# Zeroing of the scatter accumulator split into chunked DMAs interleaved with the edge loads on the sync queue

A Trainium2 kernel in raw Bass, reviewed for correctness before it was run.

## The reference

~~~python
import numpy as np
import jax
import jax.numpy as jnp
def _softmax(x, axis=-1):
    return jax.nn.softmax(x, axis=axis)
def _gelu(x):
    return jax.nn.gelu(x, approximate=True)
def _silu(x):
    return jax.nn.silu(x)
def _sigmoid(x):
    return jax.nn.sigmoid(x)
def _layernorm(x, axis=-1, eps=1e-05):
    m = jnp.mean(x, axis=axis, keepdims=True)
    v = jnp.var(x, axis=axis, keepdims=True)
    return (x - m) / jnp.sqrt(v + eps)
def _scatter_add(tgt, idx, src, axis=0):
    return tgt.at[idx].add(src)
def _segment_sum(src, seg, n):
    return jax.ops.segment_sum(src, seg, n)
kernel_name = 'mk_gnn_resnorm_d1_gnn_r32_82b123'
def setup_inputs(seed: int=0):
    np.random.seed(seed)
    _w = jnp.asarray
    def _rec_inputs():
        import jax
        import jax.numpy as jnp
        _gk = jax.random.key(seed)
        x = -1.686e-05 + 1 * jax.random.normal(jax.random.fold_in(_gk, 1), (50000, 160), jnp.float32)
        src = jax.random.randint(jax.random.fold_in(_gk, 2), (50000,), 0, 50000, jnp.int32)
        dst = jnp.minimum((50000 * jax.random.uniform(jax.random.fold_in(_gk, 3), (50000,)) ** 2.0).astype(jnp.int32), 49999)
        _o = jnp.argsort(dst, stable=True)
        src = src[_o]
        dst = dst[_o]
        edge_attr_4 = -0.000107899 + 1.00008 * jax.random.normal(jax.random.fold_in(_gk, 12), (50000, 4), jnp.float32)
        edge_attr_8 = 0.000398945 + 1.00003 * jax.random.normal(jax.random.fold_in(_gk, 13), (50000, 8), jnp.float32)
        node_vec1 = jax.random.uniform(jax.random.fold_in(_gk, 14), (50000, 1), jnp.float32, 0.0, 1)
        return (x, src, dst, edge_attr_4, edge_attr_8, node_vec1)
    x, src, dst, edge_attr_4, edge_attr_8, node_vec1 = _rec_inputs()
    def _L0_gnn_setup():
        import jax, jax.numpy as jnp
        import numpy as np
        INV3 = 1.0 / np.sqrt(3.0)
        def _fctp(x_s, x_v, attr, w0, w1):
            s = x_s @ w0 * (1.0 / np.sqrt(x_s.shape[-1])) * attr
            v = jnp.einsum('nud,uw->nwd', x_v, w1) * (1.0 / np.sqrt(x_v.shape[-2])) * attr[..., None]
            return (s, v)
        key = jax.random.key(seed)
        ks = jax.random.split(key, 16)
        N, E = (50000, 25000)
        inp = {'node_input': jax.random.normal(ks[0], (N, 160), jnp.float32), 'node_attr': jnp.ones((N, 1), jnp.float32), 'edge_attr': jax.random.normal(ks[1], (E, 4), jnp.float32), 'edge_scalars': jax.random.normal(ks[2], (E, 8), jnp.float32), 'sc_w0': jax.random.normal(ks[3], (64, 64), jnp.float32), 'sc_w1': jax.random.normal(ks[4], (32, 32), jnp.float32), 'lin1_w0': jax.random.normal(ks[5], (64, 64), jnp.float32), 'lin1_w1': jax.random.normal(ks[6], (32, 32), jnp.float32), 'fc_w1': jax.random.normal(ks[7], (8, 64), jnp.float32), 'fc_w2': jax.random.normal(ks[8], (64, 192), jnp.float32), 'lin2_w0': jax.random.normal(ks[9], (96, 64), jnp.float32), 'lin2_w1': jax.random.normal(ks[10], (96, 32), jnp.float32), 'lin3_w': jax.random.normal(ks[11], (96, 1), jnp.float32), 'edge_src': jax.random.randint(ks[12], (E,), 0, N), 'edge_dst': jax.random.randint(ks[13], (E,), 0, N), 'num_neighbors': 16}
        return inp
    _L0_gnn_all = _L0_gnn_setup()
    _L0_gnn_in = {k: v for k, v in _L0_gnn_all.items() if k in ('sc_w0', 'sc_w1', 'lin1_w0', 'lin1_w1', 'fc_w1', 'fc_w2', 'lin2_w0', 'lin2_w1', 'lin3_w')}
    del _L0_gnn_all
    return {'x': x, 'src': src, 'dst': dst, 'edge_attr_4': edge_attr_4, 'edge_attr_8': edge_attr_8, 'node_vec1': node_vec1, 'L0_gnn_sc_w0': _L0_gnn_in['sc_w0'], 'L0_gnn_sc_w1': _L0_gnn_in['sc_w1'], 'L0_gnn_lin1_w0': _L0_gnn_in['lin1_w0'], 'L0_gnn_lin1_w1': _L0_gnn_in['lin1_w1'], 'L0_gnn_fc_w1': _L0_gnn_in['fc_w1'], 'L0_gnn_fc_w2': _L0_gnn_in['fc_w2'], 'L0_gnn_lin2_w0': _L0_gnn_in['lin2_w0'], 'L0_gnn_lin2_w1': _L0_gnn_in['lin2_w1'], 'L0_gnn_lin3_w': _L0_gnn_in['lin3_w']}
def reference(x, src, dst, edge_attr_4, edge_attr_8, node_vec1, L0_gnn_sc_w0, L0_gnn_sc_w1, L0_gnn_lin1_w0, L0_gnn_lin1_w1, L0_gnn_fc_w1, L0_gnn_fc_w2, L0_gnn_lin2_w0, L0_gnn_lin2_w1, L0_gnn_lin3_w):
    import jax
    import jax.numpy as jnp
    def _L0_gnn_ref(node_input, node_attr, edge_attr, edge_scalars, sc_w0, sc_w1, lin1_w0, lin1_w1, fc_w1, fc_w2, lin2_w0, lin2_w1, lin3_w, edge_src, edge_dst, num_neighbors):
        import jax, jax.numpy as jnp
        import numpy as np
        INV3 = 1.0 / np.sqrt(3.0)
        def _fctp(x_s, x_v, attr, w0, w1):
            s = x_s @ w0 * (1.0 / np.sqrt(x_s.shape[-1])) * attr
            v = jnp.einsum('nud,uw->nwd', x_v, w1) * (1.0 / np.sqrt(x_v.shape[-2])) * attr[..., None]
            return (s, v)
        N = node_input.shape[0]
        h = jax.nn.silu(edge_scalars @ fc_w1 * (1.0 / np.sqrt(8.0)))
        weight = h @ fc_w2 * (1.0 / np.sqrt(64.0))
        xs, xv = (node_input[:, :64], node_input[:, 64:].reshape(N, 32, 3))
        sc_s, sc_v = _fctp(xs, xv, node_attr, sc_w0, sc_w1)
        f_s, f_v = _fctp(xs, xv, node_attr, lin1_w0, lin1_w1)
        gs = f_s[edge_src]
        gv = f_v[edge_src]
        ys, yv = (edge_attr[:, :1], edge_attr[:, 1:])
        w1_, w2_ = (weight[:, :64], weight[:, 64:128])
        w3_, w4_ = (weight[:, 128:160], weight[:, 160:192])
        m0a = gs * ys * w1_
        m0b = jnp.sum(gv * yv[:, None, :], -1) * INV3 * w4_
        m1a = gs[..., None] * yv[:, None, :] * w2_[..., None]
        m1b = gv * ys[..., None] * w3_[..., None]
        E = m0a.shape[0]
        edge_feat = jnp.concatenate([m0a, m0b, m1a.reshape(E, 192), m1b.reshape(E, 96)], -1)
        mid = jax.ops.segment_sum(edge_feat, edge_dst, num_segments=N)
        mid = mid / np.sqrt(float(num_neighbors))
        mid_s, mid_v = (mid[:, :96], mid[:, 96:].reshape(N, 96, 3))
        c_s, c_v = _fctp(mid_s, mid_v, node_attr, lin2_w0, lin2_w1)
        conv = jnp.concatenate([c_s, c_v.reshape(N, -1)], -1)
        scfeat = jnp.concatenate([sc_s, sc_v.reshape(N, -1)], -1)
        angle = 0.1 * (mid_s @ lin3_w) * (1.0 / np.sqrt(96.0)) * node_attr
        return jnp.cos(angle) * scfeat + jnp.sin(angle) * conv
    x = _layernorm(x + _L0_gnn_ref(x, node_vec1, edge_attr_4, edge_attr_8, L0_gnn_sc_w0, L0_gnn_sc_w1, L0_gnn_lin1_w0, L0_gnn_lin1_w1, L0_gnn_fc_w1, L0_gnn_fc_w2, L0_gnn_lin2_w0, L0_gnn_lin2_w1, L0_gnn_lin3_w, src, dst, 16), axis=-1)
    return x
_drawn_inputs = setup_inputs
def setup_inputs(seed=0):
    import zlib
    import numpy as np
    out = dict(_drawn_inputs(seed))
    spreads = {}
    factors = {'edge_attr_4': 8.0,
     'edge_attr_8': 8.0,
     'L0_gnn_lin1_w0': 8.0,
     'L0_gnn_lin1_w1': 8.0,
     'L0_gnn_fc_w1': 8.0,
     'L0_gnn_fc_w2': 8.0,
     'L0_gnn_lin2_w0': 8.0,
     'L0_gnn_lin2_w1': 8.0,
     'L0_gnn_lin3_w': 8.0}
    for name, (base, spread) in spreads.items():
        noise = np.random.default_rng([zlib.crc32(name.encode()), seed]).standard_normal(out[name].shape)
        drawn = base * np.exp(spread * noise) if base else spread * noise
        out[name] = jnp.asarray(drawn.astype(out[name].dtype))
    for name, factor in factors.items():
        out[name] = (out[name] * factor).astype(out[name].dtype)
    return out
~~~

## The kernel before

This version passed the check below.

~~~python
import concourse.bass as bass
from concourse import mybir
from contextlib import ExitStack
import math
import numpy as np
P = 128
NS, NV, MU = 64, 96, 32
ROW = NS + NV
ROWA = ROW + 1
NW = 2 * NS + 2 * MU
OUTW = ROWA + MU
G = 4
SPARE = 8
RING = 20
AHEAD = 20
CATCH_UP = 3
EPS = 1e-5
NEIGHBORS = 16.0
UNROLL = 4
class Step:
    def __init__(self, i, c):
        self.i, self.c = i, c
        self.n = c if i is None else i * UNROLL + c
    def __add__(self, d):
        return Step(self.i, self.c + d)
    def slot(self, slots=2):
        return self.c % slots
    def round(self, slots=2):
        return self.c // slots if self.i is None else self.i * (UNROLL // slots) + self.c // slots
    def within(self, count):
        return self.i is not None or 0 <= self.c < count
class Gather(Step):
    def __init__(self, i, each, c):
        self.i, self.each, self.c, self.n = i, each, c, i * each + c
    def __add__(self, d):
        return Gather(self.i, self.each, self.c + d)
    def round(self, slots=2):
        return self.i * (self.each // slots) + self.c // slots
def wait(eng, sem, count):
    if not isinstance(count, int) or count > 0:
        eng.wait_ge(sem, count)
def software_pipeline(eng, first, last, fill, drain, step):
    count = max(drain - fill + 1, 0) // UNROLL
    for k in range(first, fill):
        step(Step(None, k))
    if count:
        with eng.Fori(0, count, 1) as i:
            for u in range(UNROLL):
                step(Step(i, fill + u))
    for k in range(fill + UNROLL * count, last + 1):
        step(Step(None, k))
def gnn_program(nc, xa, x_last, src, dst, dst_rows, ea4, ea8t, fc_w1, fc_w2, lin1_s, lin1_v, lin2_a, lin2_b,
                sc_a, sc_b, ident, later, acc, out):
    fp32, i32 = mybir.dt.float32, mybir.dt.int32
    ALU, ACT = mybir.AluOpType, mybir.ActivationFunctionType
    NT = dst.shape[1]
    NPAIR = NT // 2
    NG = NT // G
    NODES = NT * P
    xa_g = xa.rearrange("(g p j) c -> g p (j c)", p=P, j=G)
    out_g = out.rearrange("(g p j) c -> g p (j c)", p=P, j=G)
    acc_g = acc[0:NODES, :].rearrange("(g p j) c -> g p (j c)", p=P, j=G)
    with ExitStack() as ctx:
        def sb(name, shape, dt=fp32):
            return ctx.enter_context(nc.sbuf_tensor(name, shape, dt))
        def ps(name):
            return ctx.enter_context(nc.psum_tensor(name, [P, 512], fp32))
        def sem(name):
            return ctx.enter_context(nc.semaphore(name))
        ident_sb = sb("ident_sb", [P, P])
        later_sb = sb("later_sb", [P, 2 * P])
        fc_w1_sb = sb("fc_w1_sb", [8, NS])
        fc_w2_sb = sb("fc_w2_sb", [P, NW])
        lin1_s_sb = sb("lin1_s_sb", [P, NS])
        lin1_v_sb = sb("lin1_v_sb", [NV, NV])
        lin2_a_sb = sb("lin2_a_sb", [P, NS + 1 + MU])
        lin2_b_sb = sb("lin2_b_sb", [P, OUTW])
        sc_a_sb = sb("sc_a_sb", [P, ROW])
        sc_b_sb = sb("sc_b_sb", [P, NS])
        half_pi = sb("half_pi", [P, 1])
        minus_half = sb("minus_half", [P, G])
        dst_i = sb("dst_i", [P, NT], i32)
        dst_f = sb("dst_f", [P, NT])
        spare_row = sb("spare_row", [P, NT], i32)
        to_spare = sb("to_spare", [P, NT])
        ea4_sb = sb("ea4_sb", [P, NT, 4])
        zeros = sb("zeros", [P, SPARE * ROWA])
        src_sb = sb("src_sb", [P, UNROLL, 2], i32)
        x_sb = sb("x_sb", [P, UNROLL, 2, ROWA])
        e8_sb = sb("e8_sb", [8, UNROLL, 2 * P])
        dstrow_sb = sb("dstrow_sb", [P, UNROLL, 2, P], i32)
        xt_sb = sb("xt_sb", [P, 2, 4 * P])
        h_sb = sb("h_sb", [P, 2, P])
        f_sb = sb("f_sb", [P, 2, 2, ROW])
        q_sb = sb("q_sb", [P, UNROLL, 2, 4])
        tm_sb = sb("tm_sb", [P, 2, 3, MU])
        ts_sb = sb("ts_sb", [P, 2, MU])
        pa_sb = sb("pa_sb", [P, 2, 2, P])
        pb_sb = sb("pb_sb", [P, 2, 2, P])
        pt_sb = sb("pt_sb", [P, 2, 4 * P])
        vq_sb = sb("vq_sb", [P, 2, MU, 3])
        feat_sb = sb("feat_sb", [P, UNROLL, 2, OUTW])
        same_sb = sb("same_sb", [P, 2, 3, P])
        junk_sb = sb("junk_sb", [P, 3, P])
        later_cnt = sb("later_cnt", [P, 2, 2])
        shift_sb = sb("shift_sb", [P, 2, 2])
        row_sb = sb("row_sb", [P, RING, 2], i32)
        comb_sb = sb("comb_sb", [P, RING, 2, ROWA])
        xn_sb = sb("xn_sb", [P, UNROLL, G, ROWA])
        cs_sb = sb("cs_sb", [P, UNROLL, G, ROWA])
        xl_sb = sb("xl_sb", [P, UNROLL, P])
        xnt_a_sb = sb("xnt_a_sb", [P, 2, G, P])
        xnt_b_sb = sb("xnt_b_sb", [P, 2, P])
        y_sb = sb("y_sb", [P, UNROLL, G, ROW])
        ang = sb("ang", [P, 2, G])
        turns = sb("turns", [P, 2, G])
        red = sb("red", [P, 2, G])
        redabs = sb("redabs", [P, 2, G])
        trig = sb("trig", [P, 2, 2, G])
        trig_a = sb("trig_a", [P, 2, 2, G])
        stats = sb("stats", [P, G, 6])
        meanvar = sb("meanvar", [P, UNROLL, G, 2])
        vareps = sb("vareps", [P, G])
        rstd = sb("rstd", [P, UNROLL, G])
        minus_mean = sb("minus_mean", [P, G])
        shift = sb("shift", [P, UNROLL, G])
        XT, Z, F, PT, OUT, COMB = (ps(n) for n in ("XT", "Z", "F", "PT", "OUT", "COMB"))
        W = ctx.enter_context(nc.psum_tensor("W", [P, 2, 512], fp32))
        xnt_banks = ((XT, PT), (F, Z))
        sc_banks = (W[:, 0, :], W[:, 1, :], OUT, COMB)
        consts = sem("consts")
        idx_in = sem("idx_in")
        zeroed_tile = sem("zeroed_tile")
        acc_zeroed = sem("acc_zeroed")
        prep = sem("prep")
        weights_scaled = sem("weights_scaled")
        gathered = [sem(f"gathered{s}") for s in range(UNROLL)]
        src_in = [sem(f"src_in{s}") for s in range(UNROLL)]
        e8_in = [sem(f"e8_in{s}") for s in range(UNROLL)]
        dstrow_in = [sem(f"dstrow_in{s}") for s in range(UNROLL)]
        scattered = [sem(f"scattered{j}") for j in range(2)]
        xt_ready, z_ready, f_ready, w_ready = sem("xt_ready"), sem("z_ready"), sem("f_ready"), sem("w_ready")
        prodt_ready, out_ready, comb_ready = sem("prodt_ready"), sem("out_ready"), sem("comb_ready")
        h_done, xt_copied, f_copied, pt_copied = sem("h_done"), sem("xt_copied"), sem("f_copied"), sem("pt_copied")
        out_copied, comb_copied = sem("out_copied"), sem("comb_copied")
        q_done, prod_done, feat_done = sem("q_done"), sem("prod_done"), sem("feat_done")
        same_done, row_done = sem("same_done"), sem("row_done")
        tm_done, ts_done, vq_done, cnt_done, spare_done = (sem(n) for n in ("tm_done", "ts_done", "vq_done", "cnt_done", "spare_done"))
        xn_in = [sem(f"xn_in{s}") for s in range(UNROLL)]
        xl_in = [sem(f"xl_in{s}") for s in range(UNROLL)]
        acc_in = [sem(f"acc_in{s}") for s in range(UNROLL)]
        stored = [sem(f"stored{s}") for s in range(UNROLL)]
        xnt_ready, xnt_copied, sc_ready = sem("xnt_ready"), sem("xnt_copied"), sem("sc_ready")
        red_done, abs_done, trig_done = sem("red_done"), sem("abs_done"), sem("trig_done")
        mv_done, eps_done, rstd_done, norm_done = (sem(n) for n in ("mv_done", "eps_done", "rstd_done", "norm_done"))
        comb_free = sem("comb_free")
        pool_passed, dve_passed, sp_passed = sem("pool_passed"), sem("dve_passed"), sem("sp_passed")
        ang_chain = sem("ang_chain")
        y_chain = sem("y_chain")
        stat_chain = sem("stat_chain")
        triga_done = sem("triga_done")
        shift_done = sem("shift_done")
        block = ctx.enter_context(nc.Block())
        N_CONSTS = 10
        @block.sync
        def _(sp):
            for to, frm in ((ident_sb, ident), (later_sb, later), (fc_w1_sb, fc_w1), (fc_w2_sb, fc_w2),
                            (lin1_s_sb, lin1_s), (lin1_v_sb, lin1_v), (lin2_a_sb, lin2_a),
                            (lin2_b_sb, lin2_b), (sc_a_sb, sc_a), (sc_b_sb, sc_b)):
                sp.dma_start(to[:, :], frm).then_inc(consts, 16)
            sp.wait_ge(zeroed_tile, 1)
            reps = acc.shape[0] // (SPARE * P)
            sp.dma_start(acc.rearrange("(p r k) c -> p r (k c)", p=P, k=SPARE),
                         zeros[:, :].rearrange("p (r c) -> p r c", r=1).to_broadcast([P, reps, SPARE * ROWA])
                         ).then_inc(acc_zeroed, 16)
            def load(k):
                wait(sp, gathered[k.slot(UNROLL)], k.round(UNROLL) * 32)
                sp.sem_inc(sp_passed, 1)
                sp.dma_start(src_sb[:, k.slot(UNROLL), :], src[k.n, :, :]).then_inc(src_in[k.slot(UNROLL)], 16)
                wait(sp, z_ready, (k + (1 - UNROLL)).n)
                sp.sem_inc(sp_passed, 1)
                sp.dma_start(e8_sb[:, k.slot(UNROLL), :], ea8t[k.n, :, :]).then_inc(e8_in[k.slot(UNROLL)], 16)
                wait(sp, same_done, (k + (1 - UNROLL)).n)
                sp.sem_inc(sp_passed, 1)
                sp.dma_start(dstrow_sb[:, k.slot(UNROLL), :, :],
                             dst_rows[k.n, :, :].rearrange("(o j) e -> o j e", o=1).to_broadcast([P, 2, P])
                             ).then_inc(dstrow_in[k.slot(UNROLL)], 16)
            software_pipeline(sp, 0, NPAIR - 1, UNROLL, NPAIR - 1, load)
            def load_nodes(g, first=False):
                wait(sp, y_chain, (g + (1 - UNROLL)).n * (2 * G))
                sp.sem_inc(sp_passed, 1)
                sp.dma_start(xn_sb[:, g.slot(UNROLL), :, :], xa_g[g.n, :, :]).then_inc(xn_in[g.slot(UNROLL)], 16)
                sp.dma_start(xl_sb[:, g.slot(UNROLL), :], x_last[g.n, :, :]).then_inc(xl_in[g.slot(UNROLL)], 16)
                if first:
                    sp.wait_ge(scattered[0], 16 * NPAIR)
                    sp.wait_ge(scattered[1], 16 * NPAIR)
                sp.dma_start(cs_sb[:, g.slot(UNROLL), :, :], acc_g[g.n, :, :]).then_inc(acc_in[g.slot(UNROLL)], 16)
            load_nodes(Step(None, 0), first=True)
            software_pipeline(sp, 1, NG - 1, UNROLL, NG - 1, load_nodes)
        @block.gpsimd
        def _(pool):
            pool.memset(zeros[:, :], 0.0).then_inc(zeroed_tile, 1)
            pool.memset(half_pi[:, :], math.pi / 2).then_inc(prep, 1)
            pool.memset(minus_half[:, :], -0.5).then_inc(prep, 1)
            pool.iota(spare_row[:, :], pattern=[[0, NPAIR], [P, 2]], base=NODES, channel_multiplier=1).then_inc(prep, 1)
            pool.sem_inc(comb_free, RING)
            def gather(g):
                wait(pool, xt_ready, (g + (1 - UNROLL)).n)
                wait(pool, q_done, (g + (1 - UNROLL)).n)
                wait(pool, src_in[g.slot(UNROLL)], (g.round(UNROLL) + 1) * 16)
                pool.sem_inc(pool_passed, 1)
                for j in range(2):
                    pool.indirect_dma_start(
                        out=x_sb[:, g.slot(UNROLL), j, :], out_offset=None, in_=xa,
                        in_offset=bass.IndirectOffsetOnAxis(ap=src_sb[:, g.slot(UNROLL), j:j + 1], axis=0),
                    ).then_inc(gathered[g.slot(UNROLL)], 16)
            def scatter(n, slot):
                pool.wait_ge(row_done, n + 1)
                pool.wait_ge(comb_copied, n + 1)
                for j in range(2):
                    wait(pool, scattered[j], n * 16)
                if not isinstance(n, int) or n > 0:
                    pool.sem_inc(comb_free, 1)
                for j in range(2):
                    pool.indirect_dma_start(
                        out=acc, out_offset=bass.IndirectOffsetOnAxis(ap=row_sb[:, slot, j:j + 1], axis=0),
                        in_=comb_sb[:, slot, j, :], in_offset=None, compute_op=ALU.add,
                    ).then_inc(scattered[j], 16)
            ahead = min(AHEAD, NPAIR)
            software_pipeline(pool, 0, ahead - 1, UNROLL, ahead - 1, gather)
            pool.wait_ge(acc_zeroed, 16)
            scatter(0, 0)
            def bodies(g0, s0, gathers, count):
                if count > 0:
                    with pool.Fori(0, count, 1) as i:
                        for u in range(RING):
                            if u * gathers // RING < (u + 1) * gathers // RING:
                                g = u * gathers // RING
                                gather(Gather(i, gathers, g0 + g))
                            scatter(i * RING + (s0 + u), (s0 + u) % RING)
            fewer = RING - UNROLL
            catch_up = min(CATCH_UP, (NPAIR - ahead) // fewer)
            bodies(ahead, 1, fewer, catch_up)
            g0, s0 = ahead + catch_up * fewer, 1 + catch_up * RING
            even = (NPAIR - g0) // RING
            bodies(g0, s0, RING, even)
            for g in range(g0 + even * RING, NPAIR):
                gather(Step(None, g))
                scatter(g - g0 + s0, (g - g0 + s0) % RING)
            for n in range(s0 + NPAIR - g0, NPAIR):
                scatter(n, n % RING)
            def node_step(k):
                pool.wait_ge(mv_done, (k + 1).n)
                wait(pool, shift_done, k.n)
                wait(pool, norm_done, (k + (1 - UNROLL)).n)
                pool.sem_inc(pool_passed, 1)
                s = k.slot(UNROLL)
                pool.tensor_scalar(vareps[:, :], meanvar[:, s, :, 1], EPS, None, ALU.add).then_inc(eps_done, 1)
                pool.tensor_scalar(minus_mean[:, :], meanvar[:, s, :, 0], -1.0, None, ALU.mult)
                pool.wait_ge(eps_done, (k + 1).n)
                pool.tensor_tensor(out=rstd[:, s, :], in0=vareps[:, :], in1=minus_half[:, :],
                                   op=ALU.pow).then_inc(rstd_done, 1)
                pool.wait_ge(rstd_done, (k + 1).n)
                pool.tensor_tensor(out=shift[:, s, :], in0=minus_mean[:, :], in1=rstd[:, s, :],
                                   op=ALU.mult).then_inc(shift_done, 1)
            software_pipeline(pool, 0, NG - 1, UNROLL, NG - 1, node_step)
        @block.tensor
        def _(pe):
            pe.wait_ge(consts, 16 * N_CONSTS)
            pe.wait_ge(weights_scaled, 1)
            def step(k):
                e = k + -4
                if e.within(NPAIR):
                    pe.wait_ge(feat_done, (e + 1).n)
                    pe.wait_ge(same_done, (e + 1).n)
                    wait(pe, comb_copied, e.n)
                    for j, b, f, start in ((0, 0, 0, True), (1, 1, 0, True), (1, 2, 1, False)):
                        last = nc.tensor.matmul(COMB[:, j * ROWA:(j + 1) * ROWA], same_sb[:, e.slot(), b, :],
                                                feat_sb[:, e.slot(UNROLL), f, 0:ROWA], start=start, stop=j == 0 or not start)
                    last.then_inc(comb_ready, 1)
                d = k + -2
                if d.within(NPAIR):
                    pe.wait_ge(pt_copied, (d + 1).n)
                    wait(pe, out_copied, d.n)
                    for j in range(2):
                        o = j * OUTW
                        nc.tensor.matmul(OUT[:, o:o + OUTW], pt_sb[:, d.slot(), (2 + j) * P:(3 + j) * P],
                                         lin2_b_sb[:, :], start=True, stop=False)
                        last = nc.tensor.matmul(OUT[:, o + NV:o + OUTW], pt_sb[:, d.slot(), j * P:(j + 1) * P],
                                                lin2_a_sb[:, :], start=False, stop=True)
                    last.then_inc(out_ready, 1)
                c = k + -1
                if c.within(NPAIR):
                    pe.wait_ge(prod_done, (c + 1).n)
                    wait(pe, pt_copied, c.n)
                    for j in range(2):
                        nc.tensor.transpose(PT[:, j * P:(j + 1) * P], pa_sb[:, c.slot(), j, :], ident_sb[:, :])
                    for j in range(2):
                        last = nc.tensor.transpose(PT[:, (2 + j) * P:(3 + j) * P], pb_sb[:, c.slot(), j, :], ident_sb[:, :])
                    last.then_inc(prodt_ready, 1)
                if k.within(NPAIR):
                    pe.wait_ge(xt_copied, (k + 1).n)
                    wait(pe, f_copied, k.n)
                    for j in range(2):
                        nc.tensor.matmul(F[:, j * ROW:j * ROW + NS], xt_sb[NS:P, k.slot(), (2 + j) * P:(3 + j) * P],
                                         lin1_s_sb[NS:P, :], start=True, stop=True)
                        last = nc.tensor.matmul(F[:, j * ROW + NS:(j + 1) * ROW],
                                                xt_sb[0:NV, k.slot(), j * P:(j + 1) * P],
                                                lin1_v_sb[:, :], start=True, stop=True)
                    last.then_inc(f_ready, 1)
                    pe.wait_ge(h_done, (k + 1).n)
                    wait(pe, prod_done, k.n)
                    for j in range(2):
                        last = nc.tensor.matmul(W[:, j, 0:NW], h_sb[j * NS:(j + 1) * NS, k.slot(), :],
                                                fc_w2_sb[j * NS:(j + 1) * NS, :], start=True, stop=True)
                    last.then_inc(w_ready, 1)
                a = k + 1
                if a.within(NPAIR):
                    wait(pe, e8_in[a.slot(UNROLL)], (a.round(UNROLL) + 1) * 16)
                    wait(pe, h_done, a.n)
                    for j in range(2):
                        last = nc.tensor.matmul(Z[j * NS:(j + 1) * NS, 0:P], fc_w1_sb[:, :],
                                                e8_sb[:, a.slot(UNROLL), j * P:(j + 1) * P], start=True, stop=True)
                    last.then_inc(z_ready, 1)
                    wait(pe, gathered[a.slot(UNROLL)], (a.round(UNROLL) + 1) * 32)
                    wait(pe, xt_copied, a.n)
                    for j in range(2):
                        nc.tensor.transpose(XT[:, j * P:(j + 1) * P], x_sb[:, a.slot(UNROLL), j, 0:P], ident_sb[:, :])
                        last = nc.tensor.transpose(XT[:, (2 + j) * P:(3 + j) * P], x_sb[:, a.slot(UNROLL), j, ROW - P:ROW], ident_sb[:, :])
                    last.then_inc(xt_ready, 1)
            software_pipeline(pe, -1, NPAIR + 3, 4, NPAIR - 2, step)
            pe.wait_ge(xt_copied, NPAIR)
            pe.wait_ge(pt_copied, NPAIR)
            pe.wait_ge(prod_done, NPAIR)
            pe.wait_ge(comb_copied, NPAIR)
            def node_step(k):
                a = k + 1
                if a.within(NG):
                    wait(pe, xn_in[a.slot(UNROLL)], (a.round(UNROLL) + 1) * 16)
                    wait(pe, xnt_copied, (a + -1).n)
                    wait(pe, xl_in[a.slot(UNROLL)], (a.round(UNROLL) + 1) * 16)
                    bank_a, bank_b = xnt_banks[a.slot()]
                    nc.tensor.transpose(bank_b[:, 0:P], xl_sb[:, a.slot(UNROLL), :], ident_sb[:, :])
                    for j in range(G):
                        last = nc.tensor.transpose(bank_a[:, j * P:(j + 1) * P], xn_sb[:, a.slot(UNROLL), j, 0:P], ident_sb[:, :])
                    last.then_inc(xnt_ready, 1)
                if k.within(NG):
                    pe.wait_ge(xnt_copied, (k + 1).n)
                    for j in range(G):
                        if k.i is not None or k.c > 0:
                            pe.wait_ge(y_chain, (k + -1).n * (2 * G) + (j + 1))
                        nc.tensor.matmul(sc_banks[j][:, 0:ROW], xnt_a_sb[:, k.slot(), j, :],
                                         sc_a_sb[:, :], start=True, stop=False)
                    for j in range(G):
                        r = j * (ROW - P)
                        last = nc.tensor.matmul(sc_banks[j][:, NV:ROW], xnt_b_sb[r:r + ROW - P, k.slot(), :],
                                                sc_b_sb[r:r + ROW - P, :], start=False, stop=True,
                                                )
                    last.then_inc(sc_ready, 1)
            software_pipeline(pe, -1, NG - 1, 1, NG - 2, node_step)
        @block.scalar
        def _(act):
            act.dma_start(dst_i[:, :], dst).then_inc(idx_in, 16)
            act.dma_start(ea4_sb[:, :, :], ea4).then_inc(idx_in, 16)
            def step(k):
                e = k + -4
                if e.within(NPAIR):
                    act.wait_ge(comb_ready, (e + 1).n)
                    act.wait_ge(comb_free, (e + 1).n)
                    nc.scalar.copy(comb_sb[:, e.n % RING, :, :], COMB[:, 0:2 * ROWA].rearrange("p (j c) -> p j c", j=2)
                                   ).then_inc(comb_copied, 1)
                d = k + -2
                if d.within(NPAIR):
                    act.wait_ge(out_ready, (d + 1).n)
                    wait(act, comb_ready, (d + (1 - UNROLL)).n)
                    nc.scalar.copy(feat_sb[:, d.slot(UNROLL), :, :], OUT[:, 0:2 * OUTW].rearrange("p (j c) -> p j c", j=2)
                                   ).then_inc(out_copied, 1)
                c = k + -1
                if c.within(NPAIR):
                    act.wait_ge(prodt_ready, (c + 1).n)
                    wait(act, out_ready, (c + -1).n)
                    nc.scalar.copy(pt_sb[:, c.slot(), :], PT[:, :]).then_inc(pt_copied, 1)
                if k.within(NPAIR):
                    act.wait_ge(f_ready, (k + 1).n)
                    wait(act, prod_done, (k + -1).n)
                    nc.scalar.copy(f_sb[:, k.slot(), :, :], F[:, 0:2 * ROW].rearrange("p (j c) -> p j c", j=2)
                                   ).then_inc(f_copied, 1)
                a = k + 1
                if a.within(NPAIR):
                    act.wait_ge(z_ready, (a + 1).n)
                    wait(act, w_ready, (a + -1).n)
                    nc.scalar.activation(h_sb[:, a.slot(), :], Z[:, 0:P], ACT.Silu, scale=1.0 / math.sqrt(8.0)
                                         ).then_inc(h_done, 1)
                    act.wait_ge(xt_ready, (a + 1).n)
                    nc.scalar.copy(xt_sb[:, a.slot(), :], XT[:, :]).then_inc(xt_copied, 1)
            software_pipeline(act, -1, NPAIR + 3, 7, NPAIR - 2, step)
            act.wait_ge(prep, 3)
            def node_step(k):
                a = k + 1
                if a.within(NG):
                    act.wait_ge(red_done, (a + 1).n)
                    wait(act, triga_done, (a + -1).n)
                    nc.scalar.activation(redabs[:, a.slot(), :], red[:, a.slot(), :], ACT.Abs).then_inc(abs_done, 1)
                    nc.scalar.activation(trig[:, a.slot(), 1, :], red[:, a.slot(), :], ACT.Sin)
                    act.wait_ge(abs_done, (a + 1).n)
                    nc.scalar.activation(trig[:, a.slot(), 0, :], redabs[:, a.slot(), :], ACT.Sin,
                                         bias=half_pi[:, :], scale=-1.0).then_inc(trig_done, 1)
                    act.wait_ge(xnt_ready, (a + 1).n)
                    wait(act, sc_ready, (a + -1).n)
                    bank_a, bank_b = xnt_banks[a.slot()]
                    nc.scalar.copy(xnt_a_sb[:, a.slot(), :, :].rearrange("p j e -> p (j e)"), bank_a[:, :])
                    nc.scalar.copy(xnt_b_sb[:, a.slot(), :], bank_b[:, 0:P]).then_inc(xnt_copied, 1)
                s = k + -2
                if s.within(NG):
                    act.wait_ge(shift_done, (s + 1).n)
                    t = s.slot(UNROLL)
                    for j in range(G):
                        last = nc.scalar.activation(y_sb[:, t, j, :], y_sb[:, t, j, :], ACT.Identity,
                                                    bias=shift[:, t, j:j + 1], scale=rstd[:, t, j:j + 1])
                    last.then_inc(norm_done, 1)
                    act.wait_ge(norm_done, (s + 1).n)
                    act.dma_start(out_g[s.n, :, :], y_sb[:, t, :, :]).then_inc(stored[t], 16)
            software_pipeline(act, -1, NG + 1, 2, NG - 2, node_step)
            for s in range(UNROLL):
                act.wait_ge(stored[s], 16 * len(range(s, NG, UNROLL)))
        @block.vector
        def _(dve):
            dve.wait_ge(consts, 16 * N_CONSTS)
            s64, s32 = 1.0 / math.sqrt(NS), 1.0 / math.sqrt(MU)
            s96 = 1.0 / math.sqrt(NS + MU) / math.sqrt(NEIGHBORS)
            for w, s in ((fc_w2_sb, s64), (lin1_s_sb, s64), (lin1_v_sb, s32), (sc_a_sb[0:NV, :], s32), (sc_a_sb[NV:P, :], s64), (sc_b_sb, s64),
                         (lin2_a_sb, s96), (lin2_b_sb, s96)):
                last = nc.vector.tensor_scalar(w[:, :], w[:, :], s, None, ALU.mult)
            last.then_inc(ang_chain, 1)
            dve.wait_ge(ang_chain, 1)
            nc.vector.tensor_scalar(lin2_a_sb[0:NS, NS:NS + 1], lin2_a_sb[0:NS, NS:NS + 1], 0.1, None, ALU.mult)
            nc.vector.tensor_scalar(lin2_b_sb[NV:P, :], lin2_b_sb[NV:P, :], 1.0 / math.sqrt(3.0), None,
                                    ALU.mult).then_inc(ang_chain, 1)
            dve.wait_ge(ang_chain, 2)
            nc.vector.tensor_scalar(lin2_b_sb[NV:P, ROW:ROWA], lin2_b_sb[NV:P, ROW:ROWA], 0.1, None,
                                    ALU.mult).then_inc(weights_scaled, 1)
            dve.wait_ge(idx_in, 32)
            nc.vector.tensor_copy(dst_f[:, :], dst_i[:, :]).then_inc(ang_chain, 1)
            dve.wait_ge(ang_chain, 3)
            dve.wait_ge(prep, 3)
            nc.vector.tensor_tensor(to_spare[:, :], spare_row[:, :], dst_f[:, :], ALU.subtract).then_inc(ang_chain, 1)
            dve.wait_ge(ang_chain, 4)
            def step(k):
                d = k + -3
                if d.within(NPAIR):
                    o = feat_sb[:, d.slot(UNROLL), :, :]
                    dve.wait_ge(out_copied, (d + 1).n)
                    nc.vector.tensor_tensor(
                        vq_sb[:, :, :, :],
                        o[:, :, ROWA:OUTW].rearrange("p j (c o) -> p j c o", o=1).to_broadcast([P, 2, MU, 3]),
                        q_sb[:, d.slot(UNROLL), :, 1:4].rearrange("p j (o c) -> p j o c", o=1).to_broadcast([P, 2, MU, 3]),
                        ALU.mult).then_inc(vq_done, 1)
                    wait(dve, dstrow_in[d.slot(UNROLL)], (d.round(UNROLL) + 1) * 16)
                    wait(dve, comb_ready, (d + -1).n)
                    for j in range(2):
                        last = nc.vector.tensor_scalar(same_sb[:, d.slot(), 2 * j:2 + j, :], dstrow_sb[:, d.slot(UNROLL), j:2, :],
                                                       dst_f[:, bass.ds(d.n * 2 + j, 1)], None, ALU.is_equal)
                    last.then_inc(same_done, 1)
                    dve.wait_ge(vq_done, (d + 1).n)
                    nc.vector.tensor_tensor(o[:, :, 0:NV], o[:, :, 0:NV],
                                            vq_sb[:, :, :, :].rearrange("p j c o -> p j (c o)"),
                                            ALU.add).then_inc(feat_done, 1)
                    dve.wait_ge(same_done, (d + 1).n)
                    for j in range(2):
                        last = nc.vector.tensor_tensor_reduce(
                            out=junk_sb[:, 2 * j:2 + j, :].rearrange("p b e -> p (b e)"),
                            in0=same_sb[:, d.slot(), 2 * j:2 + j, :].rearrange("p b e -> p (b e)"),
                            in1=later_sb[:, 0:(2 - j) * P], scale=1.0,
                            scalar=0.0, op0=ALU.mult, op1=ALU.add, accum_out=later_cnt[:, d.slot(), j:j + 1])
                    last.then_inc(cnt_done, 1)
                if d.within(NPAIR):
                    dve.wait_ge(cnt_done, (d + 1).n)
                    nc.vector.scalar_tensor_tensor(shift_sb[:, d.slot(), :], later_cnt[:, d.slot(), :], 1.0,
                                                   to_spare[:, bass.ds(d.n * 2, 2)], ALU.min, ALU.mult
                                                   ).then_inc(spare_done, 1)
                if k.within(NPAIR):
                    wait(dve, gathered[k.slot(UNROLL)], (k.round(UNROLL) + 1) * 32)
                    nc.vector.tensor_tensor(q_sb[:, k.slot(UNROLL), :, :], ea4_sb[:, bass.ds(k.n * 2, 2), :],
                                            x_sb[:, k.slot(UNROLL), :, ROW:ROWA].to_broadcast([P, 2, 4]),
                                            ALU.mult).then_inc(q_done, 1)
                if d.within(NPAIR):
                    dve.wait_ge(spare_done, (d + 1).n)
                    dve.wait_ge(comb_free, (d + 1).n)
                    nc.vector.tensor_tensor(row_sb[:, d.n % RING, :], shift_sb[:, d.slot(), :],
                                            dst_f[:, bass.ds(d.n * 2, 2)], ALU.add).then_inc(row_done, 1)
                if k.within(NPAIR):
                    f, q = f_sb[:, k.slot(), :, :], q_sb[:, k.slot(UNROLL), :, :]
                    w = W[:, :, 0:NW]
                    dve.wait_ge(q_done, (k + 1).n)
                    dve.wait_ge(f_copied, (k + 1).n)
                    nc.vector.tensor_tensor(tm_sb[:, :, :, :], f[:, :, NS:ROW].rearrange("p j (d c) -> p j d c", d=3),
                                            q[:, :, 1:4].rearrange("p j (d o) -> p j d o", o=1).to_broadcast([P, 2, 3, MU]),
                                            ALU.mult).then_inc(tm_done, 1)
                    dve.wait_ge(w_ready, (k + 1).n)
                    wait(dve, prodt_ready, (k + -1).n)
                    for j in range(2):
                        nc.vector.scalar_tensor_tensor(pa_sb[:, k.slot(), j, 0:NS], f[:, j, 0:NS], q[:, j, 0:1],
                                                       w[:, j, 0:NS], ALU.mult, ALU.mult)
                    dve.wait_ge(tm_done, (k + 1).n)
                    nc.vector.tensor_reduce(ts_sb[:, :, :], tm_sb[:, :, :, :].rearrange("p j d c -> p j c d"),
                                            mybir.AxisListType.X, ALU.add).then_inc(ts_done, 1)
                    for j in range(2):
                        nc.vector.scalar_tensor_tensor(
                            pb_sb[:, k.slot(), j, 0:NV].rearrange("p (d c) -> p d c", d=3),
                            f[:, j, NS:ROW].rearrange("p (d c) -> p d c", d=3), q[:, j, 0:1],
                            w[:, j, 2 * NS:2 * NS + MU].rearrange("p (o c) -> p o c", o=1).to_broadcast([P, 3, MU]),
                            ALU.mult, ALU.mult)
                    nc.vector.tensor_tensor(pa_sb[:, k.slot(), :, NS:P], f[:, :, 0:NS], w[:, :, NS:2 * NS], ALU.mult)
                    dve.wait_ge(ts_done, (k + 1).n)
                    nc.vector.tensor_tensor(pb_sb[:, k.slot(), :, NV:P], ts_sb[:, :, :], w[:, :, 2 * NS + MU:NW],
                                            ALU.mult).then_inc(prod_done, 1)
            software_pipeline(dve, 0, NPAIR + 2, 6, NPAIR - 1, step)
            C1, C2, C3 = 6.28125, 0.0019350051879882812, 3.019916050561733e-07
            MAGIC = 1.5 * 2.0 ** 23
            PI = 3.1415925
            LINKS = 6
            def angle(a):
                an, tu, t = ang[:, a.slot(), :], turns[:, a.slot(), :], a.slot(UNROLL)
                at = a.n * LINKS + 4
                wait(dve, acc_in[t], (a.round(UNROLL) + 1) * 16)
                wait(dve, xn_in[t], (a.round(UNROLL) + 1) * 16)
                nc.vector.tensor_tensor(an, cs_sb[:, t, :, ROW], xn_sb[:, t, :, ROW], ALU.mult).then_inc(ang_chain, 1)
                yield
                dve.wait_ge(ang_chain, at + 1)
                nc.vector.tensor_scalar(tu, an, 1.0 / (2.0 * math.pi), MAGIC, ALU.mult, ALU.add).then_inc(ang_chain, 1)
                yield
                dve.wait_ge(ang_chain, at + 2)
                nc.vector.tensor_scalar(tu, tu, MAGIC, None, ALU.subtract).then_inc(ang_chain, 1)
                yield
                for n, c in enumerate((C1, C2, C3)):
                    dve.wait_ge(ang_chain, at + 3 + n)
                    nc.vector.scalar_tensor_tensor(an, tu, -c, an, ALU.mult, ALU.add).then_inc(ang_chain, 1)
                    yield
                dve.wait_ge(ang_chain, at + 6)
                wait(dve, trig_done, (a + -1).n)
                nc.vector.tensor_scalar(red[:, a.slot(), :], an, -PI, PI, ALU.max, ALU.min).then_inc(red_done, 1)
                yield
            def node_step(k):
                a = k + 2
                links = angle(a) if a.within(NG) else iter(())
                if k.within(NG):
                    t = k.slot(UNROLL)
                    ta = trig_a[:, k.slot(), :, :]
                    dve.wait_ge(triga_done, (k + 1).n)
                    dve.wait_ge(sc_ready, (k + 1).n)
                    wait(dve, stored[t], k.round(UNROLL) * 16)
                    for j in range(G):
                        nc.vector.scalar_tensor_tensor(y_sb[:, t, j, :], sc_banks[j][:, 0:ROW],
                                                       ta[:, 0, j:j + 1], xn_sb[:, t, j, 0:ROW],
                                                       ALU.mult, ALU.add).then_inc(y_chain, 1)
                        next(links, None)
                    for j in range(G):
                        dve.wait_ge(y_chain, k.n * 2 * G + (j + 1))
                        nc.vector.scalar_tensor_tensor(y_sb[:, t, j, :], cs_sb[:, t, j, 0:ROW],
                                                       ta[:, 1, j:j + 1], y_sb[:, t, j, :],
                                                       ALU.mult, ALU.add).then_inc(y_chain, 1)
                        next(links, None)
                    for j in range(G):
                        dve.wait_ge(y_chain, k.n * 2 * G + G + (j + 1))
                        nc.vector.bn_stats(stats[:, j, :], y_sb[:, t, j, :]).then_inc(stat_chain, 1)
                    for j in range(G):
                        dve.wait_ge(stat_chain, k.n * G + (j + 1))
                        dve.sem_inc(dve_passed, 1)
                        last = nc.vector.bn_aggr(meanvar[:, t, j, :], stats[:, j, :])
                    last.then_inc(mv_done, 1)
                for _ in links:
                    pass
                b = k + 1
                if b.within(NG):
                    dve.wait_ge(trig_done, (b + 1).n)
                    attr = xn_sb[:, b.slot(UNROLL), :, ROW:ROWA].rearrange("p g o -> p o g")
                    nc.vector.tensor_tensor(trig_a[:, b.slot(), :, :], trig[:, b.slot(), :, :],
                                            attr.to_broadcast([P, 2, G]), ALU.mult).then_inc(triga_done, 1)
            software_pipeline(dve, -2, NG - 1, UNROLL, NG - 3, node_step)
def layouts(x, src, dst, edge_attr_4, edge_attr_8, node_vec1, sc_w0, sc_w1, lin1_w0, lin1_w1, fc_w1,
            fc_w2, lin2_w0, lin2_w1, lin3_w, tiles):
    n, e = x.shape[0], src.shape[0]
    rows = tiles * P
    f32 = np.float32
    xa = np.zeros((rows, ROWA), f32)
    xa[:n, :NV], xa[:n, NV:ROW], xa[:n, ROW] = x[:, NS:], x[:, :NS], node_vec1[:, 0]
    src_p = np.zeros(rows, np.int32)
    src_p[:e] = src
    dst_p = np.full(rows, n, np.int32)
    dst_p[:e] = dst
    ea4 = np.zeros((rows, 4), f32)
    ea4[:e] = edge_attr_4
    ea8 = np.zeros((rows, 8), f32)
    ea8[:e] = edge_attr_8
    def by_component(w, rows_grouped, cols_grouped):
        u, c = w.shape
        m = np.zeros((u, 3, c, 3), f32)
        for d in range(3):
            m[:, d, :, d] = w
        if rows_grouped:
            m = m.transpose(1, 0, 2, 3).reshape(3 * u, c, 3)
        else:
            m = m.reshape(3 * u, c, 3)
        if cols_grouped:
            m = m.transpose(0, 2, 1)
        return np.ascontiguousarray(m.reshape(3 * u, 3 * c))
    lin2_a = np.zeros((P, NS + 1 + MU), f32)
    lin2_a[:NS, :NS] = lin2_w0[:NS]
    lin2_a[:NS, NS] = lin3_w[:NS, 0]
    lin2_a[NS:, NS + 1:] = lin2_w1[:NS]
    lin2_b = np.zeros((P, OUTW), f32)
    lin2_b[:NV, :NV] = by_component(lin2_w1[NS:], True, False)
    lin2_b[NV:, NV:ROW] = lin2_w0[NS:]
    lin2_b[NV:, ROW] = lin3_w[NS:, 0]
    sc_a = np.zeros((P, ROW), f32)
    sc_a[:NV, :NV] = by_component(sc_w1, False, False)
    sc_a[NV:, NV:] = sc_w0[:P - NV]
    order = np.arange(P)
    return {
        "xa": xa,
        "x_last": np.ascontiguousarray(xa[:, P:ROW].reshape(tiles // G, P, G * (ROW - P))),
        "src": np.ascontiguousarray(src_p.reshape(P, tiles // 2, 2).transpose(1, 0, 2)),
        "dst": dst_p.reshape(P, tiles),
        "dst_rows": np.ascontiguousarray(dst_p.reshape(P, tiles).T).reshape(tiles // 2, 2, P),
        "ea4": ea4.reshape(P, tiles, 4),
        "ea8t": np.ascontiguousarray(ea8.reshape(P, tiles // 2, 2, 8).transpose(1, 3, 2, 0)).reshape(tiles // 2, 8, 2 * P),
        "fc_w1": np.asarray(fc_w1),
        "fc_w2": np.concatenate([fc_w2, fc_w2]),
        "lin1_s": np.concatenate([lin1_w0, lin1_w0]),
        "lin1_v": by_component(lin1_w1, False, True),
        "lin2_a": lin2_a,
        "lin2_b": lin2_b,
        "sc_a": sc_a,
        "sc_b": np.concatenate([sc_w0[P - NV:]] * G),
        "ident": np.eye(P, dtype=f32),
        "later": (np.arange(2 * P)[None, :] > order[:, None]).astype(f32),
    }
def kernel(x, src, dst, edge_attr_4, edge_attr_8, node_vec1, L0_gnn_sc_w0, L0_gnn_sc_w1, L0_gnn_lin1_w0,
           L0_gnn_lin1_w1, L0_gnn_fc_w1, L0_gnn_fc_w2, L0_gnn_lin2_w0, L0_gnn_lin2_w1, L0_gnn_lin3_w):
    import concourse.bacc as bacc
    from concourse.bass_utils import run_bass_kernel_spmd
    n = x.shape[0]
    tiles = -(-max(n + 1, src.shape[0]) // (P * 2 * G)) * 2 * G
    arrays = layouts(*(np.asarray(a) for a in (
        x, src, dst, edge_attr_4, edge_attr_8, node_vec1, L0_gnn_sc_w0, L0_gnn_sc_w1, L0_gnn_lin1_w0,
        L0_gnn_lin1_w1, L0_gnn_fc_w1, L0_gnn_fc_w2, L0_gnn_lin2_w0, L0_gnn_lin2_w1, L0_gnn_lin3_w)), tiles)
    nc = bacc.Bacc("TRN2", target_bir_lowering=False, num_devices=1)
    args = {k: nc.dram_tensor(k, a.shape, mybir.dt.from_np(a.dtype), kind="ExternalInput").ap()
            for k, a in arrays.items()}
    args["acc"] = nc.dram_tensor("acc", [(tiles + SPARE) * P, ROWA], mybir.dt.float32, kind="Internal").ap()
    args["out"] = nc.dram_tensor("out", [tiles * P, ROW], mybir.dt.float32, kind="ExternalOutput").ap()
    gnn_program(nc, **args)
    r = run_bass_kernel_spmd(nc, [arrays], core_ids=[0])
    got = r.results[0]["out"][:n]
    return np.concatenate([got[:, NV:], got[:, :NV]], axis=1)
~~~

## The change

The accumulator in DRAM was cleared by one large DMA that stood in front of the first edge loads. The new code issues the first four pairs of loads at once. It then clears `acc` in 50 chunks of `SPARE * P` rows, three after each following load, and paces the chunks on `acc_zeroed` so that only two are in flight. The Pool engine starts its scatter-adds once all chunks have landed, so the zeroing hides behind the first gathers and edge computation.

~~~diff
--- before.py
+++ after.py
@@ -13,8 +13,9 @@
 SPARE = 8
 RING = 20
 AHEAD = 20
 CATCH_UP = 3
+ZEROS_EACH = 3
 EPS = 1e-5
 NEIGHBORS = 16.0
 UNROLL = 4
 class Step:
@@ -58,8 +59,10 @@
     NG = NT // G
     NODES = NT * P
     xa_g = xa.rearrange("(g p j) c -> g p (j c)", p=P, j=G)
     out_g = out.rearrange("(g p j) c -> g p (j c)", p=P, j=G)
+    ZEROS = acc.shape[0] // (SPARE * P)
+    acc_z = acc.rearrange("(c p k) r -> c p (k r)", p=P, k=SPARE)
     acc_g = acc[0:NODES, :].rearrange("(g p j) c -> g p (j c)", p=P, j=G)
     with ExitStack() as ctx:
         def sb(name, shape, dt=fp32):
             return ctx.enter_context(nc.sbuf_tensor(name, shape, dt))
@@ -167,13 +170,12 @@
             for to, frm in ((ident_sb, ident), (later_sb, later), (fc_w1_sb, fc_w1), (fc_w2_sb, fc_w2),
                             (lin1_s_sb, lin1_s), (lin1_v_sb, lin1_v), (lin2_a_sb, lin2_a),
                             (lin2_b_sb, lin2_b), (sc_a_sb, sc_a), (sc_b_sb, sc_b)):
                 sp.dma_start(to[:, :], frm).then_inc(consts, 16)
-            sp.wait_ge(zeroed_tile, 1)
-            reps = acc.shape[0] // (SPARE * P)
-            sp.dma_start(acc.rearrange("(p r k) c -> p r (k c)", p=P, k=SPARE),
-                         zeros[:, :].rearrange("p (r c) -> p r c", r=1).to_broadcast([P, reps, SPARE * ROWA])
-                         ).then_inc(acc_zeroed, 16)
+            def zero(c):
+                wait(sp, acc_zeroed, (c - 1) * 16)
+                sp.sem_inc(sp_passed, 1)
+                sp.dma_start(acc_z[c, :, :], zeros[:, :]).then_inc(acc_zeroed, 16)
             def load(k):
                 wait(sp, gathered[k.slot(UNROLL)], k.round(UNROLL) * 32)
                 sp.sem_inc(sp_passed, 1)
                 sp.dma_start(src_sb[:, k.slot(UNROLL), :], src[k.n, :, :]).then_inc(src_in[k.slot(UNROLL)], 16)
@@ -184,9 +186,23 @@
                 sp.sem_inc(sp_passed, 1)
                 sp.dma_start(dstrow_sb[:, k.slot(UNROLL), :, :],
                              dst_rows[k.n, :, :].rearrange("(o j) e -> o j e", o=1).to_broadcast([P, 2, P])
                              ).then_inc(dstrow_in[k.slot(UNROLL)], 16)
-            software_pipeline(sp, 0, NPAIR - 1, UNROLL, NPAIR - 1, load)
+            for k in range(UNROLL):
+                load(Step(None, k))
+            bodies = min(ZEROS // (UNROLL * ZEROS_EACH), NPAIR // UNROLL - 1)
+            c0 = ZEROS - bodies * UNROLL * ZEROS_EACH
+            sp.wait_ge(zeroed_tile, 1)
+            for c in range(c0):
+                zero(c)
+            if bodies:
+                with sp.Fori(0, bodies, 1) as i:
+                    for u in range(UNROLL):
+                        load(Step(i, UNROLL + u))
+                        for c in range(ZEROS_EACH):
+                            zero(i * (UNROLL * ZEROS_EACH) + (c0 + u * ZEROS_EACH + c))
+            k0 = UNROLL * (1 + bodies)
+            software_pipeline(sp, k0, NPAIR - 1, k0, NPAIR - 1, load)
             def load_nodes(g, first=False):
                 wait(sp, y_chain, (g + (1 - UNROLL)).n * (2 * G))
                 sp.sem_inc(sp_passed, 1)
                 sp.dma_start(xn_sb[:, g.slot(UNROLL), :, :], xa_g[g.n, :, :]).then_inc(xn_in[g.slot(UNROLL)], 16)
@@ -227,9 +243,9 @@
                         in_=comb_sb[:, slot, j, :], in_offset=None, compute_op=ALU.add,
                     ).then_inc(scattered[j], 16)
             ahead = min(AHEAD, NPAIR)
             software_pipeline(pool, 0, ahead - 1, UNROLL, ahead - 1, gather)
-            pool.wait_ge(acc_zeroed, 16)
+            pool.wait_ge(acc_zeroed, ZEROS * 16)
             scatter(0, 0)
             def bodies(g0, s0, gathers, count):
                 if count > 0:
                     with pool.Fori(0, count, 1) as i:
~~~

## The check

The check is the build for the chip, then a run in the instruction-level simulator with its race detector on. The run must end, and the outputs must be finite and agree with the reference within bounds. The ways it can end:

A. it passes
B. a data race: two accesses to the same memory (SBUF, PSUM or DRAM) that nothing orders, a PSUM bank conflict among them
C. a semaphore race: a wait that different increments can meet, or an increment or clear that is not ordered with a wait and can change what the wait sees
D. deadlock or hang: instructions wait on each other for ever, whether the build finds the cycle, the simulator stops, or the run times out
E. NaN or inf turns up in an output or on the way
F. wrong values: finite, but they differ from the reference by more than the check allows
G. a read of memory that was never written or still holds another tile's data, or an access out of bounds
H. the build refuses the kernel: no space, an operand or instruction that the hardware rules do not allow, or a check of the builder such as low-precision accumulation
I. the chip stops the program with an error

## The review, before the run

Sizes first. With 50000 nodes and edges, `tiles` is 392, so `NPAIR` is 196 and `acc` has 400 * 128 = 51200 rows. `ZEROS` is 51200 / 1024 = 50. `bodies` is min(50 // 12, 48) = 4, and `c0` is 50 - 48 = 2.

**Coverage and bounds.** The straight chunks are 0 and 1. The loop gives `i * 12 + 2 + u * 3 + c`, which runs from 2 to 49, so every chunk is written once. `acc_z[c]` is [128, 1288] and `zeros` is [128, 8 * 161], so the shapes match. The destinations are disjoint, so the zero DMAs cannot race with one another on data.

**Loads.** Pairs 0 to 3 come first and the new loop covers 4 to 19. `k0` is 20, and the remaining pipeline runs 44 bodies of four, up to 195. `Step(i, UNROLL + u)` has slot `u` and round `i + 1`, so the `gathered` wait asks for `(i + 1) * 32`, as before.

**Zero to scatter.** `pool.wait_ge(acc_zeroed, ZEROS * 16)` needs 800, which is all 50 increments of 16. No subset can meet it. The accumulating scatters, and later the `cs_sb` loads, are therefore ordered behind every chunk.

**Source tile.** `sp.wait_ge(zeroed_tile, 1)` precedes the first chunk, and nothing writes `zeros` again.

**Deadlock.** Pool gathers pairs 0 to 19 before it waits for 800. The loads mixed with the zeros stop at pair 19, which needs `gathered` and `same_done` only for pair 15. `comb_free` starts at 20, so DVE and ScalarE get that far without a scatter. The zeros wait only for earlier zeros. There is no cycle.

**Builder.** A runtime index into a DRAM view and a runtime wait count both occur already in the old code. `c - 1` on a loop expression is new in form, since the old code adds negative constants, but it is an ordinary operation.

**The pacing wait.** This line deserves the least trust:

`wait(sp, acc_zeroed, (c - 1) * 16)`

When `zero(c)` reaches it, `c` DMAs have been issued, all on one semaphore, and up to `c * 16` increments can arrive. For `c` of 0 and 1 the count is not positive, so chunks 0 and 1 go out with no wait between them. `zero(2)` then waits for 16 while both may be in flight. Chunk 0's sixteen increments can meet it, as can chunk 1's, or eight of each.

The same holds at every later trip. `zero(3)` waits for 32 with three DMAs issued, and only the first two were meant to be counted. The load waits placed between chunk 1 and chunk 2 do not depend on any zero DMA, so they do not order chunks 0 and 1.

Issue order on the sync queue does not settle it. The Trainium skill's page "DMA: Bandwidth & Descriptors" says that completion is not FIFO per issuing engine. It also says that two DMAs in flight on one semaphore let a partial wait pass on the later one's increments, and it asks for one semaphore per in-flight slot.

The rest of the kernel keeps that discipline. `src_in`, `e8_in`, `dstrow_in`, `acc_in` and `stored` have one semaphore per slot. `scattered[j]` waits for `n * 16` before scatter `n` is issued. `consts` and `idx_in` are waited on only at their full totals. `acc_zeroed` is the only semaphore with a partial wait over two DMAs in flight.

The data would still be right, because the wait only throttles and Pool waits for the full 800. So wrong values are unlikely. A detector that judges waits by which increments can satisfy them should still refuse it, whatever the data does. `c * 16`, or two alternating semaphores, would close the ambiguity. A pass requires the detector to treat DMAs of one queue as completing in order, or to ignore waits that guard no memory.

Numerics are unchanged from the version that passed.

Chances: A 0.24, B 0.04, C 0.64, D 0.02, E 0.01, F 0.01, G 0.01, H 0.02, I 0.01.

Forecast: C

## The result

The version failed with a semaphore race.

~~~text
SemaphoreRace: SP (I-130) waits for semaphore $103 acc_zeroed >= 16, which can be met by SP (I-88) (incremented it to 16) and also by SP (I-90) (incremented it to 32): on hardware the wait may pass after either.
~~~

## The repair

A later version passed the same check. Against the failing version:

~~~diff
--- before.py
+++ after.py
@@ -30,11 +30,11 @@
         return self.c // slots if self.i is None else self.i * (UNROLL // slots) + self.c // slots
     def within(self, count):
         return self.i is not None or 0 <= self.c < count
-class Gather(Step):
+class Numbered(Step):
     def __init__(self, i, each, c):
         self.i, self.each, self.c, self.n = i, each, c, i * each + c
     def __add__(self, d):
-        return Gather(self.i, self.each, self.c + d)
+        return Numbered(self.i, self.each, self.c + d)
     def round(self, slots=2):
         return self.i * (self.each // slots) + self.c // slots
 def wait(eng, sem, count):
@@ -134,7 +134,7 @@
         consts = sem("consts")
         idx_in = sem("idx_in")
         zeroed_tile = sem("zeroed_tile")
-        acc_zeroed = sem("acc_zeroed")
+        acc_zeroed = [sem(f"acc_zeroed{s}") for s in range(UNROLL)]
         prep = sem("prep")
         weights_scaled = sem("weights_scaled")
         gathered = [sem(f"gathered{s}") for s in range(UNROLL)]
@@ -172,9 +172,9 @@
                             (lin2_b_sb, lin2_b), (sc_a_sb, sc_a), (sc_b_sb, sc_b)):
                 sp.dma_start(to[:, :], frm).then_inc(consts, 16)
             def zero(c):
-                wait(sp, acc_zeroed, (c - 1) * 16)
+                wait(sp, acc_zeroed[c.slot(UNROLL)], c.round(UNROLL) * 16)
                 sp.sem_inc(sp_passed, 1)
-                sp.dma_start(acc_z[c, :, :], zeros[:, :]).then_inc(acc_zeroed, 16)
+                sp.dma_start(acc_z[c.n, :, :], zeros[:, :]).then_inc(acc_zeroed[c.slot(UNROLL)], 16)
             def load(k):
                 wait(sp, gathered[k.slot(UNROLL)], k.round(UNROLL) * 32)
                 sp.sem_inc(sp_passed, 1)
@@ -191,15 +191,17 @@
                 load(Step(None, k))
             bodies = min(ZEROS // (UNROLL * ZEROS_EACH), NPAIR // UNROLL - 1)
             c0 = ZEROS - bodies * UNROLL * ZEROS_EACH
+            if bodies and c0 < UNROLL:
+                bodies, c0 = bodies - 1, c0 + UNROLL * ZEROS_EACH
             sp.wait_ge(zeroed_tile, 1)
             for c in range(c0):
-                zero(c)
+                zero(Step(None, c))
             if bodies:
                 with sp.Fori(0, bodies, 1) as i:
                     for u in range(UNROLL):
                         load(Step(i, UNROLL + u))
                         for c in range(ZEROS_EACH):
-                            zero(i * (UNROLL * ZEROS_EACH) + (c0 + u * ZEROS_EACH + c))
+                            zero(Numbered(i, UNROLL * ZEROS_EACH, c0 + u * ZEROS_EACH + c))
             k0 = UNROLL * (1 + bodies)
             software_pipeline(sp, k0, NPAIR - 1, k0, NPAIR - 1, load)
             def load_nodes(g, first=False):
@@ -244,7 +246,8 @@
                     ).then_inc(scattered[j], 16)
             ahead = min(AHEAD, NPAIR)
             software_pipeline(pool, 0, ahead - 1, UNROLL, ahead - 1, gather)
-            pool.wait_ge(acc_zeroed, ZEROS * 16)
+            for s in range(UNROLL):
+                pool.wait_ge(acc_zeroed[s], 16 * len(range(s, ZEROS, UNROLL)))
             scatter(0, 0)
             def bodies(g0, s0, gathers, count):
                 if count > 0:
@@ -252,7 +255,7 @@
                         for u in range(RING):
                             if u * gathers // RING < (u + 1) * gathers // RING:
                                 g = u * gathers // RING
-                                gather(Gather(i, gathers, g0 + g))
+                                gather(Numbered(i, gathers, g0 + g))
                             scatter(i * RING + (s0 + u), (s0 + u) % RING)
             fewer = RING - UNROLL
             catch_up = min(CATCH_UP, (NPAIR - ahead) // fewer)
~~~

## Why

**The fault.** `zero(c)` put every chunk on the one semaphore `acc_zeroed` and waited one chunk short of what had been issued:

`wait(sp, acc_zeroed, (c - 1) * 16)`

`sp.dma_start(acc_z[c, :, :], zeros[:, :]).then_inc(acc_zeroed, 16)`

When `zero(c)` reaches its wait, `c` DMAs have been issued, worth up to `c * 16` increments, and the wait asks for sixteen fewer. Any one chunk not known to have landed may therefore be the missing one.

**How the message arises.** `ZEROS` is 50, `bodies` is 4 and `c0` is 2. Chunks 0 and 1 run before the loop. Their counts are -16 and 0, and the helper `wait` emits nothing for an integer that is not positive, so neither waits.

On the first loop trip, with `u` and the inner `c` both 0, the chunk number is 2 and the count is 16. No other chunk gives the value 16, and Pool's wait is for 800, so I-130 is that wait. Only chunks 0 and 1 have been issued on the semaphore by then. They are I-88 and I-90, with one `sem_inc` on `sp_passed` between them.

Nothing ties the value 16 to chunk 0, so the tool reports that the wait "can be met by" either. The `load` placed between chunk 1 and chunk 2 waits on `gathered`, `z_ready` and `same_done`, none of which depends on a zero DMA. It cannot order the two.

**What the repair does.** `acc_zeroed` becomes four semaphores, and the wait becomes `wait(sp, acc_zeroed[c.slot(UNROLL)], c.round(UNROLL) * 16)`. Chunk `c` uses semaphore `c % 4` and waits for `c // 4` completions, which is every chunk issued earlier on that semaphore. No subset can meet it, and at most one chunk per semaphore is in flight.

`Step(None, c)` and `Numbered(i, UNROLL * ZEROS_EACH, ...)` supply the slot and round. A trip has 12 chunks, a multiple of 4, so slots repeat from trip to trip and `round` grows by 3.

Pool must follow the split. Its waits become 208, 208, 192 and 192, which add up to the old 800.

This is a cure and not a silencing: each wait now states a fact about particular chunks. It also changes the pacing from about two chunks in flight to four.

**Other lines.** Renaming `Gather` to `Numbered`, and the rename at the `gather` call, change nothing in the program.

The guard `if bodies and c0 < UNROLL:` turns `bodies` 4, `c0` 2 into 3 and 14. The loop then covers chunks 14 to 49, `k0` becomes 16, and no wait in the loop asks for 0. Without it, the loop's chunks 2 and 3 would wait for a runtime count of 0 on the first trip.

**Not settled.** No run shows whether the guard is needed for the check. The message names only the wait for 16; by the same arithmetic every later chunk has the same ambiguity, but no run lists them. A wait of `c * 16` on the single semaphore should also pass, with one chunk in flight at a time: not run.

## On a chip

Probably no wrong data: by the code the chunks are disjoint, `zeros` is only read after its memset, and Pool waits for the full 800, so an early pass merely loosens the pacing. The ambiguity itself is real on hardware: the Trainium skill's page "DMA: Bandwidth & Descriptors" says that completion is not FIFO per issuing engine and that a partial wait can be filled by a later DMA's increments. No chip run is shown.

## The review in hindsight

The review was right in letter and in place. The deciding step was to count issued DMAs against the wait: "When `zero(c)` reaches it, `c` DMAs have been issued, all on one semaphore, and up to `c * 16` increments can arrive." It then worked out `zero(2)` waiting for 16 with chunks 0 and 1 both able to meet it, which is the pair the tool named. It also checked that the loads between the zeros order nothing.

It separated the wait from the data: the values stay right because Pool waits for 800, yet the wait is ambiguous. The doubt it left open was whether a detector would treat DMAs of one queue as completing in order, or "ignore waits that guard no memory". The run answers both for this wait, which was refused although both DMAs come from one queue and it guards no memory. No real flaw shows; the two cures it proposed were not the one taken and remain not run.

## What to carry to other kernels

When one large DMA is split into paced chunks, count at every wait how many increments can have been issued on that semaphore before it passes. A wait for less than that total, but for more than is already known to have landed, can be met by different DMAs if those not yet known to have landed can be in flight together, even when they are issued in order from one queue. Give each chunk in flight its own semaphore and wait there for all that was issued on it before. The check applies to pacing waits too, including one that protects no memory.
